# A change to a kernel

A Trainium2 kernel in raw Bass. Each change is traced through the code before it is run; then its result is given, and at the end why.

## The inputs

From the reference program:

~~~python
kernel_name = 'mk_xattn_ffn_d4_seqx_r8_3eec24'
~~~

The reference program's inputs, by name, type and shape:

~~~text
x: float32 [4, 256, 256]
ctx_2048: float32 [4, 1601, 256]
mask_BxS2_bk0: bool [4, 1601]
L0_ffn_gate_w: float32 [32, 256]
L0_ffn_w_gate_proj: float32 [32, 96, 256]
L0_ffn_w_up_proj: float32 [32, 96, 256]
L0_ffn_w_down_proj: float32 [32, 256, 96]
L1_xattn_decay: float32 []
L1_xattn_W_in: float32 [256, 256]
L1_xattn_b_in: float32 [256]
L1_xattn_W_out: float32 [256, 256]
L1_xattn_b_out: float32 [256]
L1_xattn_gamma: float32 [256]
L1_xattn_beta: float32 [256]
L1_ffn_gate_w: float32 [8, 256]
L1_ffn_router_bias: float32 [8]
L1_ffn_W1: float32 [8, 256, 176]
L1_ffn_W3: float32 [8, 256, 176]
L1_ffn_W2: float32 [8, 176, 256]
L1_ffn_sw1: float32 [352, 256]
L1_ffn_sw3: float32 [352, 256]
L1_ffn_sw2: float32 [256, 352]
L2_xattn_wq: float32 [256, 2048]
L2_xattn_wk: float32 [256, 512]
L2_xattn_wv: float32 [256, 512]
L2_xattn_wo: float32 [2048, 256]
L2_xattn_wk_ctx: float32 [256, 512]
L2_xattn_wv_ctx: float32 [256, 512]
L2_xattn_q_norm_w: float32 [128]
L2_xattn_k_norm_w: float32 [128]
L2_ffn_Wr: float32 [256, 4]
L2_ffn_br: float32 [4]
L2_ffn_Wg: float32 [4, 256, 1024]
L2_ffn_Wu: float32 [4, 256, 1024]
L2_ffn_Wd: float32 [4, 1024, 256]
L3_xattn_Wq: float32 [256, 256]
L3_xattn_Wk: float32 [256, 256]
L3_xattn_Wv: float32 [256, 256]
L3_ffn_w_gate: float32 [1024, 256]
L3_ffn_w_up: float32 [1024, 256]
L3_ffn_w_down: float32 [256, 1024]
~~~

## The kernel

This version passes the check below. Parts that the changes do not touch are left out, as marked.

~~~python
from contextlib import ExitStack
import numpy as np
import concourse.bass as bass
from concourse import mybir
F32 = mybir.dt.float32
F32R = mybir.dt.float32r
BF16 = mybir.dt.bfloat16
F16 = mybir.dt.float16
I32 = mybir.dt.int32
U8 = mybir.dt.uint8
ACT = mybir.ActivationFunctionType
ALU = mybir.AluOpType
AX = mybir.AxisListType
P = 128
B, S, D = 4, 256, 256
DC = D // P
TB = S // P
NT = B * TB
NTOK = B * S
M = 1601
MC = -(-M // P)
# ... lines 22 to 24 left out
LN_EPS = 1e-5
# ... lines 26 to 28 left out
MOE = {"L0": (32, 96, 0), "L1": (8, 176, 352)}
E2, F2 = 4, 1024
TILES2 = NT + E2 - 1
S_PAD = 2112
QH, KH, HD = 16, 4, 128
REP = QH // KH
H3, D3 = 32, 8
HG = 4
NG = H3 // HG
# ... lines 38 to 44 left out
class Steps:
    def __init__(self, sem):
        self.sem, self.base, self.done, self.i, self.per = sem, 0, 0, None, 0
    def then(self, engine, instruction):
        instruction.then_inc(self.sem, 1)
        self.done += 1
        value = self.base + self.done
        engine.wait_ge(self.sem, value if self.i is None else self.i * self.per + value)
# ... lines 53 to 57 left out
def program(nc, t, out):
    with ExitStack() as stack:
        def sem(name):
            return stack.enter_context(nc.semaphore(name))
# ... lines 62 to 66 left out
        def bank(n, width=BANK, at=0):
            return psum[:, n * BANK + at:n * BANK + at + width]
        x = sb("x", [P, NT, D])
        xn = sb("xn", [P, NT, D])
        xT = sb("xT", [P, DC, NTOK])
        ident = sb("ident", [P, P])
        identb = sb("identb", [P, P], BF16)
        identh = sb("identh", [P, P], F16)
        half_power = sb("half_power", [P, 2 * HD])
        zerob = sb("zerob", [1, BANK], BF16)
        ones = sb("ones", [P, P])
        stats = sb("stats", [P, NT, 6])
        mv = sb("mv", [P, NT, 2])
        veps = sb("veps", [P, NT])
        rstd = sb("rstd", [P, NT])
# ... lines 82 to 96 left out
        x_upd = sem("x_upd")
        ln_veps, ln_rstd = sem("ln_veps"), sem("ln_rstd")
        xn_done = sem("xn_done")
        xT_ps = sem("xT_ps")
        xT_cp = sem("xT_cp")
        later_consts, s_pland = sem("later_consts"), sem("s_pland")
        s_in = nc.dram_tensor("s_in_dram", (TILES2 * P, D), F32, kind="Internal").ap()
        s_out = nc.dram_tensor("s_out_dram", (TILES2 * P, D), F32, kind="Internal").ap()
        dve_steps = Steps(sem("dve_steps"))
# ... lines 106 to 108 left out
        UPDATES = [NT, NT, NT, NT, 2 * B * KH * TB, NT, B * NG, NT]
        X_AT = [sum(UPDATES[:k]) for k in range(len(UPDATES) + 1)]
# ... lines 111 to 118 left out
        def norm_vector(v, at, src):
            k = at["k"]
            for n in range(NT):
                ins = v.bn_stats(stats[:, n, :], src[:, n, :])
            dve_steps.then(v, ins)
            for n in range(NT):
                ins = v.bn_aggr(mv[:, n, :], stats[:, n, :])
            dve_steps.then(v, ins)
            v.tensor_scalar(veps[:, :], mv[:, :, 1], LN_EPS, None, ALU.add).then_inc(ln_veps, 1)
            v.wait_ge(ln_rstd, k + 1)
            for n in range(NT):
                v.tensor_scalar(xn[:, n, :], src[:, n, :], mv[:, n, 0:1], rstd[:, n:n + 1],
                                ALU.subtract, ALU.mult).then_inc(xn_done, 1)
        def norm_pool(g, at):
            g.wait_ge(ln_veps, at["k"] + 1)
            g.tensor_tensor(rstd[:, :], veps[:, :], half_power[:, 0:NT], ALU.pow).then_inc(ln_rstd, 1)
        def norm_tensor(pe, at):
            for n in range(NT):
                pe.wait_ge(xn_done, NT * at["k"] + n + 1)
                for c in range(DC):
                    last_t = pe.transpose(bank(2 * c + n // 4, P, (n % 4) * P),
                                          xn[:, n, c * P:(c + 1) * P], ident[:, :])
                if n % 4 == 3:
                    last_t.then_inc(xT_ps, 1)
        def norm_scalar(act, at):
            for q in range(4):
                hf, c = q // 2, q % 2
                act.wait_ge(xT_ps, at["ps"] + hf + 1)
                act.activation(xT[:, c, hf * HALF:(hf + 1) * HALF], bank(2 * c + hf),
                               ACT.Copy).then_inc(xT_cp, 1)
# ... lines 149 to 310 left out
        BLOCKS = [("L0", 0), ("L0", 1), ("L1", 0), ("L1", 1)]
        RUN_A = (0, 1, 2, 3)
        STAGES = list(MOE)
        FIRST = [sum(moe_chunks(name) for name, _ in BLOCKS[:k]) for k in range(len(BLOCKS) + 1)]
# ... lines 315 to 433 left out
        def moe_pool(g, run):
            norm_root(g, NORMS[run[0]][-1], 0)
            first, end = FIRST[run[0]], FIRST[run[-1] + 1]
# ... lines 437 to 485 left out
        def moe_scalar(act, run):
# ... lines 487 to 493 left out
            first, end = FIRST[run[0]], FIRST[run[-1] + 1]
# ... lines 495 to 749 left out
        def turn_weights(pe, k):
            name, _ = BLOCKS[k]
# ... lines 752 to 768 left out
        def moe_tensor(pe, run):
# ... lines 770 to 809 left out
            def down(m):
                k, s = block_of(m), m % 2
                begin, end = m == FIRST[k], m == FIRST[k + 1] - 1
# ... lines 813 to 822 left out
            first, end = FIRST[run[0]], FIRST[run[-1] + 1]
# ... lines 824 to 910 left out
        NS = len(STEPS)
# ... lines 912 to 961 left out
        def need(engine, semaphore, count):
            if not (isinstance(count, int) and count <= 0):
                engine.wait_ge(semaphore, count)
# ... lines 965 to 971 left out
        def l2_turns(engine, turn, steps=None):
# ... lines 973 to 1014 left out
        def l2x_pool(g_):
            def sums(g, c):
# ... lines 1017 to 1023 left out
                first = l2_p[(c - 1) % 3] if j == 1 else l2_acc[k]
# ... lines 1025 to 1028 left out
            def turn(g, slot, n):
                for c in range(NS):
                    at, step = ahead(c, 1, g, n)
                    if g is None and c == SECOND_HALF_AT[1]:
                        norm_root(g_, ATTENTION_NORMS[1], 1)
                    if at is not None:
                        sums(at, step)
                    if n is None:
                        continue
                    if c == 2:
                        g_.wait_ge(l2_qmsd, n + 1)
                        g_.tensor_tensor(l2_qrs[:, :], l2_qms[:, :], half_power[:, 0:U], ALU.pow).then_inc(l2_qrsd, 1)
                    for place, q in enumerate(GROUPS):
                        if c == KSQ_AT[q] + 1:
                            nb = min(4, KC - 4 * q)
                            g_.wait_ge(l2_kmsd, n * KG + (place + 1))
                            g_.tensor_tensor(l2_krs[:, q, 0:nb], l2_kms[:, q, 0:nb], half_power[:, 0:nb], ALU.pow).then_inc(l2_krsd, 1)
                            g_.wait_ge(l2_krsd, n * KG + (place + 1))
                            g_.tensor_tensor(l2_kn[place % 2][:, 0:nb, :], l2_kraw[place % 2][:, 0:nb, :],
                                             l2_krs[:, q, 0:nb].unsqueeze(2).to_broadcast([P, nb, HD]), ALU.mult)\
                                .then_inc(l2_knd, 1)
            l2_turns(g_, turn)
        def l2x_scalar(act):
# ... lines 1052 to 1054 left out
            def exp(g, c):
# ... lines 1056 to 1058 left out
                last = c - 3 if c >= 3 else NS - 2 + c if c < 2 else NS - 3
# ... lines 1060 to 1062 left out
                src = bank(c % 3)[0:r, :]
# ... lines 1064 to 1069 left out
            def turn(g, slot, n):
                new = 1 - slot
                for c in range(NS):
                    if n is not None and c < TB:
# ... lines 1074 to 1076 left out
                        src = bank(shared_bank(n, "project", c))
# ... lines 1078 to 1081 left out
                    elif n is not None and c < NPROJ:
# ... lines 1083 to 1090 left out
                        act.activation(l2_vhi[new][0:r, j, :], kv[0:r, HD:2 * HD], ACT.Copy).then_inc(l2_kvc, 1)
# ... lines 1092 to 1119 left out
                    for k in range(TB):
                        if c == QT_AT[k]:
                            act.wait_ge(l2_qT, n * TB + (k + 1))
                            act.activation(l2_qThi[new][:, k, :], bank(7), ACT.Copy).then_inc(l2_qTh, 1)
            l2_turns(act, turn)
            products(TURNS - 1, 1)
        def l2x_vector(v):
            v.wait_ge(x_upd, X_AT[4])
# ... lines 1128 to 1150 left out
            def add_out(g, k, half):
# ... lines 1152 to 1160 left out
                ins.then_inc(x_upd, 1)
# ... lines 1162 to 1171 left out
            def prepare(c, slot, n):
# ... lines 1173 to 1178 left out
                if TB <= c < NPROJ:
# ... lines 1180 to 1182 left out
                    v.tensor_tensor(l2_vlo[slot][0:r, j, :], bank(shared_bank(n, "project", c), 2 * HD)[0:r, HD:2 * HD],
                                    l2_vhi[slot][0:r, j, :].bitcast(F32), ALU.subtract).then_inc(l2_vl, 1)
# ... lines 1185 to 1201 left out
                if c == 6:
                    v.wait_ge(l2_qrsd, n + 1)
                    v.tensor_tensor(l2_q[:, :, :, :].rearrange("p k r n -> p (k r) n"),
                                    l2_qb[:, :, :, :].rearrange("p k r n -> p (k r) n"),
                                    l2_qrs[:, :].unsqueeze(2).to_broadcast([P, U, HD]), ALU.mult).then_inc(l2_qnd, 1)
# ... lines 1207 to 1230 left out
            def turn(g, slot, n):
                for c in range(NS):
                    at, step = ahead(c, 1, g, n)
                    if at is not None:
                        rest(at, step)
                    if g is None and c == SECOND_HALF_AT[0]:
                        norm_stats(v, x_rows, 1)
                    if g is None and c == SECOND_HALF_AT[2]:
                        attention_rows(v, 1)
                    if n is not None:
                        prepare(c, 1 - slot, n)
                        if c == TOP_AT:
                            tops(n, 0)
                        if c == M_AT:
                            shifts(n, 1 - slot, 0)
                    if g is not None:
                        if c == 0:
                            tops(g, 1)
                        if c == M1_AT:
                            shifts(g, slot, 1)
                        for k, turns_ago in ((0, 0), (1, 1)):
                            if isinstance(g, int) and g < turns_ago:
                                continue
                            if c == SUM_AT[k]:
                                inverse(g - turns_ago, k)
                            for half in range(2):
                                if c == Y_AT[k][half]:
                                    add_out(g - turns_ago, k, half)
# ... lines 1259 to 1262 left out
        def l2x_tensor(pe):
            def scores(g, slot, c):
# ... lines 1265 to 1271 left out
                last = c - 3 if c >= 3 else NS - 2 + c if c < 2 else NS - 3
                need(pe, l2_e, (g * (2 * NS) + 2 * (last + 1)) if c >= 3 else g * (2 * NS) + 2 * (last - NS + 1))
                dst = bank(c % 3)[0:even, :]
                keys = slice(a, a + even)
# ... lines 1276 to 1295 left out
            def sums(g, k):
                pe.wait_ge(l2_accd, g * NS + (TILE_END[k] + 1))
                if k == 1:
                    pe.wait_ge(x_upd, g * (2 * TB) + (X_AT[4] + 2))
# ... lines 1300 to 1302 left out
            def output(g, k, half):
# ... lines 1304 to 1307 left out
                else:
                    pe.wait_ge(x_upd, (g * TB + k) * 2 + (X_AT[4] + 1))
# ... lines 1310 to 1315 left out
            def maxima(g, k):
                pe.wait_ge(l2_top, g * TB + (k + 1))
                pe.transpose(bank(7, P)[0:REP, :], l2_mx[:, k * REP:(k + 1) * REP], ident[:, :]).then_inc(l2_mT, 1)
# ... lines 1319 to 1331 left out
            def search(slot, n, k, h, q):
                i = SEARCH.index((k, h, q))
                a, z = piece_cols(k, q)
                pe.wait_ge(l2_kTh, n * KG + (GROUPS.index(q) + 1))
# ... lines 1336 to 1342 left out
            def project(c, slot, n):
# ... lines 1344 to 1346 left out
                if c < NPROJ:
                    bank_free("project", c, n)
                    dst = bank(shared_bank(n, "project", c))
# ... lines 1350 to 1384 left out
            def turn(g, slot, n):
                for c in range(NS):
# ... lines 1387 to 1401 left out
                    if g is not None:
# ... lines 1403 to 1408 left out
                        if c == M1_AT:
                            if later:
                                pe.wait_ge(x_upd, g * (2 * TB) + X_AT[4])
# ... lines 1412 to 1446 left out
        s_yg = sb("s_yg", [P, NT, D], F32, top)
# ... lines 1448 to 1455 left out
        s_pos = sb("s_pos", [P, NT], I32, top)
# ... lines 1457 to 1465 left out
        (s_guland, s_dland, s_routing, s_routed, s_exp, s_scat, s_hd, s_yd, s_yland, s_got, ff_xTp, ff_xTd, ff_gu, ff_gd, ff_hTp,
         ff_hTd, ff_dn) = (sem(n) for n in (
# ... lines 1468 to 1479 left out
        def top_sync(sp):
# ... lines 1481 to 1487 left out
            sp.wait_ge(x_upd, X_AT[5])
            sp.dma_start(s_rw[:, :, :], t["L2_router"]).then_inc(s_pland, 16)
            sp.dma_start(s_rb[:, :], t["L2_rbias"].to_broadcast([P, E2])).then_inc(s_pland, 16)
            for e in range(E2):
                sp.dma_start(s_wd[:, e, :, :], t["L2_down"][:, e, :, :]).then_inc(s_dland, 16)
            sp.wait_ge(s_scat, 16 * NT)
            for n, (a, z) in enumerate(SX):
                sp.dma_start(s_xs[:, a:z, :], s_in[a * P:z * P, :].rearrange("(i p) d -> p i d", p=P)).then_inc(s_xland[n], 16)
            for i in range(TILES2):
                if i == TILES2 - 1:
                    first_sync(sp)
                sp.wait_ge(s_yd, i + 1)
                sp.dma_start(s_out[i * P:(i + 1) * P, :], s_xs[:, i, :]).then_inc(s_yland, 16)
        def top_pool(g):
            g.wait_ge(s_routed, 3)
            g.wait_ge(s_pland, 64)
            for n in range(NT):
                g.indirect_dma_start(s_in[:, :], bass.IndirectOffsetOnAxis(s_pos[:, n:n + 1], 0), xn[:, n, :], None)\
# ... lines 1506 to 1515 stand in the diff
            act.activation(s_a[:, :, :], s_log[:, :, :], ACT.Exp).then_inc(s_exp, 1)
            act.preload_act_table(ACT.Silu)
            def gate(i):
                for a in range(2):
                    act.wait_ge(ff_gu, 2 * i + a + 1)
                    act.activation(s_g[i % 2][:, a * HF:(a + 1) * HF], bank(a), ACT.Silu).then_inc(ff_gd, 1)
            gate(0)
            for i in range(TILES2):
                if i + 1 < TILES2:
                    gate(i + 1)
                need(act, ff_dn, i - 1)
# ... lines 1527 to 1530 left out
        def top_vector(v):
            v.wait_ge(x_upd, X_AT[5])
# ... lines 1533 to 1542 left out
            v.tensor_tensor(s_log[:, :, :], s_log[:, :, :], wide(s_max[:, :]), ALU.subtract).then_inc(s_routed, 1)
# ... lines 1544 to 1568 left out
            v.tensor_copy(s_pos[:, :], s_posf[:, :]).then_inc(s_routed, 1)
# ... lines 1570 to 1573 left out
            def turned(i):
                v.wait_ge(ff_xTp, i + 1)
                v.tensor_copy(s_xT[:, :, i * P:(i + 1) * P], bank(7, D).rearrange("p (c m) -> p c m", c=DC))\
                    .then_inc(ff_xTd, 1)
            def product(i):
                need(v, ff_hTp, 2 * (i - 1))
# ... lines 1580 to 1582 left out
                    v.tensor_tensor(s_h[i % 2][:, cols], bank(2 + a), s_g[i % 2][:, cols], ALU.mult).then_inc(s_hd, 1)
            turned(0)
            turned(1)
            product(0)
            for i in range(TILES2):
                if i + 1 < TILES2:
                    product(i + 1)
                if i + 2 < TILES2:
# ... lines 1591 to 1599 stand in the diff
            norm_tensor(pe, ln_top)
            pe.wait_ge(xT_cp, ln_top["cp_end"])
            pe.wait_ge(s_pland, 64)
            for n in range(NT):
                for c in range(DC):
                    mm = pe.matmul(bank(7, E2, n * E2), xT[:, c, n * P:(n + 1) * P], s_rw[:, c, :], start=(c == 0), stop=(c == DC - 1))
            mm.then_inc(s_routing, 1)
# ... lines 1607 to 1614 left out
            def turn(i):
                for n, (a, _) in enumerate(SX):
                    if i == a:
                        pe.wait_ge(s_xland[n], 16)
                need(pe, ff_xTd, i)
                for c in range(DC):
                    mm = pe.transpose(bank(7, P, c * P), s_xs[:, i, c * P:(c + 1) * P], ident[:, :])
                mm.then_inc(ff_xTp, 1)
# ... lines 1623 to 1644 left out
            for i in range(TILES2):
# ... lines 1646 to 1654 left out
                if i + 2 < TILES2:
                    turn(i + 2)
                if i == 0:
                    pe.wait_ge(s_dland, 16 * E2)
                down2(i)
        ln_l3x = norm_plan()
        l3 = ExitStack()
        W3 = 4 * D3
        N3 = MC + TB
        NP = NG // 2
        C3 = 2 * MC
# ... lines 1666 to 1671 stand in the diff
        FIRST_HALF, SECOND_HALF, SQUARES, POWER, PAIRS, TURN = (beside(at) for at in (0, 3, 4, 5, 12, 15))
        assert max(TURN) < STEPS3 - 3
        assert PT * (NP - 1) == MC - 1 and N3 - PT * (NP - 1) <= PT and N3 == 2 * NG - 1
        assert C3 % 2 == 0 and (2 * C3) % 4 == 0 and NP % 2 == 0
        def ring(i, c):
            return (i * C3 + c) % 4
        l3_wq = sb("l3_wq", [P, DC, D], F32, l3)
        l3_xb = sb("l3_xb", [P, DC, S], F32, l3)
        l3_v1 = sb("l3_v1", [P, MC, H3, D3], F32, l3)
        l3_kT1 = sb("l3_kT1", [P, NG, MC * P], F16, l3)
        l3_qT1 = sb("l3_qT1", [P, NG, HG, S], F16, l3)
        l3_vs = [sb(f"l3_vs{n}", [P, MC, HG, 32], F32, l3) for n in range(2)]
# ... lines 1684 to 1689 left out
        l3_v0 = sb("l3_v0", [P, MC, H3, D3], F32, l3)
# ... lines 1691 to 1695 left out
        l3_ct = [sb(f"l3_ct{m}", [P, DC, P], F32, l3) for m in range(PT)]
        l3_wkv = sb("l3_wkv", [P, DC, 2 * D], F32, l3)
        l3_raw = [sb(f"l3_raw{n}", [P, D], F32, l3) for n in range(PT)]
        l3_sq = sb("l3_sq", [P, D], F32, l3)
        l3_n = sb("l3_n", [P, D], F32, l3)
        l3_ms = [sb(f"l3_ms{n}", [P, H3], F32, l3) for n in range(PT)]
        l3_rs = [sb(f"l3_rs{n}", [P, H3], F32, l3) for n in range(PT)]
        l3_pairs = [sb(f"l3_pairs{n}", [P, H3, 4, D3], F16, l3) for n in range(2)]
# ... lines 1704 to 1709 stand in the diff
             "l3_od l3_oT").split())
        def l3_steps(step):
# ... lines 1712 to 1722 stand in the diff
            part, k = slice(n * W3, (n + 1) * W3), t - MC
            return l3_qT0[part, :, n, k * P:(k + 1) * P], turned_bank(t).rearrange("p (g m) -> p g m", g=NG)[part, :, :]
        def l3_tile(sp, b, j, m):
            sp.dma_start(l3_ct[m][:, :, :], t["ctx_tiles"][b, bass.ds(j, 1)].rearrange("o p c m -> p (o c) m"))\
                .then_inc(l3_cland[m], 16)
        def first_sync(sp):
            sp.wait_ge(ff_gu, 2 * TILES2)
            sp.dma_start(l3_wkv[:, :, :], t["L3_kv"]).then_inc(l3_wland, 16)
            for m in range(PT):
# ... lines 1732 to 1883 stand in the diff
            def stage(b, n, before):
                need(g, l3_vsd, n + b * NG)
                g.wait_ge(l3_pv, before)
                g.tensor_tensor(l3_none2[:, :], half_power[:, 0:1], half_power[:, 0:1], ALU.mult)
                g.tensor_copy(l3_vs[n % 2][:, :, :, 0:D3], l3_v[b % 2][:, :, n * HG:(n + 1) * HG, :]).then_inc(l3_vsd, 1)
            def power(new, q):
                g.wait_ge(l3_msd, new * N3 + q + 1)
                g.tensor_tensor(l3_rs[q % PT][:, :], l3_ms[q % PT][:, :], half_power[:, 0:H3], ALU.pow).then_inc(l3_rsd, 1)
            def step(b, new, s):
# ... lines 1893 to 1897 left out
                elif j == 0 and new is not None:
                    g.wait_ge(l3_kvd, 2 * (new * N3 + MC))
# ... lines 1900 to 1903 left out
        def l3x_scalar(act):
            first_scalar(act)
            def pair(b, i, odd):
                for c in range(C3):
                    act.wait_ge(l3_s, i * (2 * C3) + (b * (NP * C3) + odd * C3 + c + 1))
                    act.activation(l3_p[ring(odd, c)][:, :], psum[:, (c % 2) * 2 * BANK:(c % 2 + 1) * 2 * BANK], ACT.Exp,
                                   scale=float(D3) ** -0.5).then_inc(l3_e, 1)
            for b in range(B):
                with act.Fori(0, NP // 2) as i:
                    for odd in range(2):
# ... lines 1914 to 1920 stand in the diff
                raw = l3_raw[m][:, :]
                v.wait_ge(l3_kv, k + 1)
                if q < MC:
                    v.tensor_copy(raw, bank(6, D)).then_inc(l3_kvd, 1)
                    v.tensor_copy(l3_v[new % 2][:, q, :, :], heads(bank(6, D, D))).then_inc(l3_kvd, 1)
                else:
                    v.tensor_copy(raw, bank(6, D)).then_inc(l3_kvd, 2)
                v.wait_ge(l3_kvd, k * 2 + 2)
                dve_steps.then(v, v.tensor_tensor(l3_sq[:, :], raw, raw, ALU.mult))
                dve_steps.then(v, v.tensor_reduce(l3_ms[m][:, :], heads(l3_sq[:, :]), AX.X, ALU.add))
                v.tensor_scalar(l3_ms[m][:, :], l3_ms[m][:, :], 1.0 / D3, RMS_EPS, ALU.mult, ALU.add)\
                    .then_inc(l3_msd, 1)
            def pairs(new, q):
                m = q % PT
                v.wait_ge(l3_rsd, new * N3 + q + 1)
                norm = heads(l3_n[:, :])
                dve_steps.then(v, v.tensor_tensor(norm, heads(l3_raw[m][:, :]),
                                                  l3_rs[m][:, :].unsqueeze(2).to_broadcast([P, H3, D3]), ALU.mult))
                both = norm.unsqueeze(2).to_broadcast([P, H3, 2, D3])
                dst = l3_pairs[q % 2]
                hi, lo = (dst[:, :, 0::2, :], dst[:, :, 1::2, :]) if q < MC else (dst[:, :, 0:2, :], dst[:, :, 2:4, :])
                dve_steps.then(v, v.tensor_copy(hi, both))
                v.tensor_tensor(lo, both, hi, ALU.subtract).then_inc(l3_pd, 1)
            def turned(new, q):
                v.wait_ge(l3_T, new * N3 + q + 1)
                v.memset(l3_none[:, :], 0.0)
                src = bank(7).bitcast(F16).rearrange("p (g m) -> p g m", g=NG)
                if q < MC:
                    ins = v.tensor_copy(l3_kT[new % 2][:, :, q * P:(q + 1) * P], src)
                else:
                    k = q - MC
                    for n in range(HG):
                        part = slice(n * W3, (n + 1) * W3)
                        ins = v.tensor_copy(l3_qT[new % 2][part, :, n, k * P:(k + 1) * P], src[part, :, :])
                ins.then_inc(l3_Td, 1)
            def gather(b, n):
                cols = n % 2 * S
                v.wait_ge(l3_pv, b * STEPS3 + (n + 1) * MC)
                dve_steps.then(v, v.tensor_copy(l3_o[n % 2][:, :], bank(4, S, cols)))
                v.tensor_tensor(l3_o[n % 2][:, :], bank(5, S, cols), l3_o[n % 2][:, :], ALU.add).then_inc(l3_od, 1)
            def add_out(b, n):
                v.wait_ge(l3_oT, b * NG + n + 1)
                got = bank(7, TB * P).rearrange("p (k h d) -> p k h d", k=TB, h=HG)
                dve_steps.then(v, v.reciprocal(l3_rec[:, :, :], got[:, :, :, D3]))
                dve_steps.then(v, v.tensor_tensor(l3_y[:, :, :, :], got[:, :, :, 0:D3],
                                                  l3_rec[:, :, :].unsqueeze(3).to_broadcast([P, TB, HG, D3]), ALU.mult))
                row = x[:, b * TB:(b + 1) * TB, n * (HG * D3):(n + 1) * (HG * D3)]
                v.tensor_tensor(row, row, l3_y[:, :, :, :].rearrange("p k h d -> p k (h d)"), ALU.add).then_inc(x_upd, 1)
# ... lines 1969 to 1974 stand in the diff
                    turned(new, TURN[s - 1])
                if j == OUT_AT and done[0] >= 0:
                    add_out(*done)
                if b == B - 1 and j == OUT_AT and n % 2:
                    f3_early(v, n // 2, 0)
                elif b == B - 1 and j == OUT_AT and n:
                    f3_early(v, n // 2 - 1, 1)
                if new is not None:
                    if s in SQUARES:
                        squares(new, SQUARES[s])
                    if s in PAIRS:
                        pairs(new, PAIRS[s])
# ... lines 1987 to 1990 left out
        def l3x_tensor(pe):
            first_tensor(pe)
            def project(new, q, half):
                k, m = new * N3 + q, q % PT
                context = q < MC
                if half == 0:
                    if context:
                        pe.wait_ge(l3_cland[m], 16 * (new * len(range(m, MC, PT)) + q // PT + 1))
# ... lines 1999 to 2004 left out
                if half == DC - 1:
                    mm.then_inc(l3_kv, 1)
            def turn(b, new, q, s):
                k = new * N3 + q
                pe.wait_ge(l3_pd, k + 1)
                pe.wait_ge(l3_Td, k)
                pe.wait_ge(x_upd, b * NG + (s - OUT_AT) // MC + X_AT[6])
                src = l3_pairs[q % 2][:, :, :, :].rearrange("p h a d -> p (h a d)")
                for n in range(NG):
                    mm = pe.transpose(bank(7).bitcast(F16)[:, n * P:(n + 1) * P], src[:, n * P:(n + 1) * P], identh[:, :])
                mm.then_inc(l3_T, 1)
            def scores(b, s):
# ... lines 2017 to 2022 stand in the diff
                        rows = slice(a * 2 * W3, (a + 1) * 2 * W3)
                        queries = l3_qT[b % 2][rows, n, 2 * a:2 * a + 2, :].rearrange("p h s -> p (h s)")
                        mm = pe.matmul(bank(s % 2 * 2 + a)[r:r + 32, :],
                                       l3_kT[b % 2][rows, n, j * P + r:j * P + r + 32], queries, start=True, stop=True)
                mm.then_inc(l3_s, 1)
            def values(b, s):
                n, j = s // MC, s % MC
                if j == 0:
                    pe.wait_ge(l3_vsd, b * NG + n + 1)
                    need(pe, l3_od, b * NG + n)
                pe.wait_ge(l3_e, b * STEPS3 + s + 1)
                for h in range(HG):
# ... lines 2035 to 2039 left out
            def output(b, n):
                pe.wait_ge(l3_od, b * NG + n + 1)
                pe.wait_ge(x_upd, b * NG + n + X_AT[6])
                if b + 1 < B:
                    pe.wait_ge(l3_Td, (b + 1) * N3 + sum(1 for at in TURN if at < (n + 1) * MC + OUT_AT))
                for k in range(TB):
                    mm = pe.transpose(bank(7, P, k * P), l3_o[n % 2][:, k * P:(k + 1) * P], ident[:, :])
                mm.then_inc(l3_oT, 1)
            def step(b, new, s):
                n, j = s // MC, s % MC
                done = (b, n - 1) if n else (b - 1, NG - 1)
                if s + 2 < STEPS3:
                    scores(b, s + 2)
                elif new is not None:
                    scores(new, s + 2 - STEPS3)
# ... lines 2055 to 2060 stand in the diff
                    if s in TURN:
                        turn(b, new, TURN[s], s)
                    if s in FIRST_HALF:
                        project(new, FIRST_HALF[s], 0)
                    if s in SECOND_HALF:
                        project(new, SECOND_HALF[s], 1)
            scores(0, 0)
            scores(0, 1)
# ... lines 2069 to 2088 left out
        (f3_wsumd, f3_wtot, f3_wqd, f3_xqd, f3_hread, f3_hsd, f3_hqd) = (sem(n) for n in (
            "f3_wsumd f3_wtot f3_wqd f3_xqd f3_hread f3_hsd f3_hqd").split())
        ROOTS = ATTENTION_NORMS[-1] + 1
        BEFORE_LAST = (B - 1) * TB
        def f3_stats(v, first, end):
# ... lines 2094 to 2099 left out
            v.tensor_scalar(veps[:, first:end], mv[:, first:end, 1], LN_EPS, None, ALU.add).then_inc(h_ve, 1)
        def f3_root(g, part):
            first, end = (0, BEFORE_LAST) if part == 0 else (BEFORE_LAST, NT)
            g.wait_ge(h_ve, ROOTS + part + 1)
            g.tensor_tensor(rstd[:, first:end], veps[:, first:end], half_power[:, 0:end - first], ALU.pow).then_inc(h_rs, 1)
        def f3_rows(v, part, first, end):
            v.wait_ge(h_rs, ROOTS + part + 1)
# ... lines 2107 to 2121 left out
        def f3_turned(v, b, at):
            v.wait_ge(ff_xTp, TILES2 + b + 1)
            v.tensor_scalar(f3_xT[:, :, b * S:(b + 1) * S], bank(at).rearrange("p (c s) -> p c s", c=DC), MAGIC, None,
                            ALU.subtract).then_inc(ff_xTd, 1)
        def f3_ternary(v, n):
            dve_steps.then(v, v.tensor_scalar(f3_w[n], f3_w[n], f3_wr[:, n:n + 1], MAGIC, ALU.mult, ALU.add))
            dve_steps.then(v, v.tensor_scalar(f3_w[n], f3_w[n], MAGIC - 1, MAGIC + 1, ALU.max, ALU.min))
            v.wait_ge(l3_vsd, (B - 1) * NG)
            v.tensor_scalar(f3_wq[n], f3_w[n], MAGIC, None, ALU.subtract).then_inc(f3_wqd, 1)
        def f3_early(v, i, half):
            if (i, half) == (0, 0):
                v.wait_ge(x_upd, X_AT[6] + (B - 1) * NG)
# ... lines 2134 to 2175 left out
        def l3f_sync(sp):
# ... lines 2177 to 2179 left out
            for b in range(B):
                sp.wait_ge(x_upd, X_AT[7] + (b + 1) * TB)
# ... lines 2182 to 2185 left out
        def l3f_vector(v):
# ... lines 2187 to 2200 left out
            def add_rows(n):
                v.wait_ge(ff_dn, TILES2 + n + 1)
                v.scalar_tensor_tensor(x[:, n, :], bank(6 + n % 2, D), f3_hd[:, n:n + 1], x[:, n, :], ALU.mult, ALU.add)\
                    .then_inc(x_upd, 1)
            v.wait_ge(x_upd, X_AT[7])
# ... lines 2206 to 2216 left out
        def l3f_scalar(act):
            act.preload_act_table(ACT.Silu)
            act.wait_ge(x_upd, X_AT[7])
# ... lines 2220 to 2225 left out
            for n in range(NT):
# ... lines 2227 to 2231 left out
                for a in range(2):
                    act.wait_ge(ff_hTp, 2 * (TILES2 + n) + a + 1)
                    act.activation(f3_hT[n % 2][:, a * FC // 2:(a + 1) * FC // 2, :].rearrange("p c n -> p (c n)"), bank(4 + a),
                                   ACT.Copy, bias=-MAGIC).then_inc(ff_hTd, 1)
# ... lines 2236 to 2273 left out
        def _(sp):
# ... lines 2275 to 2282 left out
        def _(g):
# ... lines 2284 to 2294 left out
        def _(act):
# ... lines 2296 to 2305 left out
        def _(v):
# ... lines 2307 to 2315 left out
        def _(pe):
# ... lines 2317 to 2324 left out
def kernel(**inputs):
# ... lines 2326 to 2346 left out
    e0, h0, _ = MOE["L0"]
# ... lines 2348 to 2405 left out
    for name, value in data.items():
        value = _np.ascontiguousarray(value)
# ... lines 2408 to 2415 left out
~~~

## The check

Each version is built for the chip and then run in the instruction-level simulator with its race detector on. The run must end, and the outputs must be finite and agree with the reference within bounds. A version can fail by a data race, a semaphore race, a deadlock, NaN or inf, wrong values, a read of memory that it has not written, or a refusal by the build. The simulator fills memory that was never written with NaN and refuses most reads of bytes that still belong to an earlier tile.

## Change 1, to the kernel above

~~~diff
--- before.py
+++ after.py
@@ -1506,10 +1506,6 @@
                     .then_inc(s_scat, 16)
             g.wait_ge(ff_gu, 2 * TILES2)
             g.memset(l3_qT0[:, :, :, :].rearrange("p g h s -> p (g h s)").bitcast(F32), 0.0).then_inc(l3_init, 1)
-            g.wait_ge(s_yland, 16 * TILES2)
-            for n in range(NT):
-                g.indirect_dma_start(s_yg[:, n, :], None, s_out[:, :], bass.IndirectOffsetOnAxis(s_pos[:, n:n + 1], 0))\
-                    .then_inc(s_got, 16)
         def top_scalar(act):
             act.preload_act_table(ACT.Exp)
             act.wait_ge(s_routed, 1)
@@ -1591,9 +1587,16 @@
                     turned(i + 2)
                 v.wait_ge(ff_dn, i + 1)
                 v.tensor_copy(s_xs[:, i, :], bank(6, D)).then_inc(s_yd, 1)
-        def combine(v):
-            v.wait_ge(s_got, 16 * NT)
-            for n in range(NT):
+        def gather_rows(g, first, end):
+            for n in range(first, end):
+                g.indirect_dma_start(s_yg[:, n, :], None, s_out[:, :], bass.IndirectOffsetOnAxis(s_pos[:, n:n + 1], 0))\
+                    .then_inc(s_scat if n < TB else s_got, 16)
+        def combine(v, first, end):
+            if first == 0:
+                v.wait_ge(s_scat, 16 * (NT + TB))
+            else:
+                v.wait_ge(s_got, 16 * (NT - TB))
+            for n in range(first, end):
                 v.scalar_tensor_tensor(x[:, n, :], s_yg[:, n, :], s_w[:, n:n + 1], x[:, n, :], ALU.mult, ALU.add).then_inc(x_upd, 1)
         def top_tensor(pe):
             pe.wait_ge(x_upd, X_AT[5])
@@ -1666,6 +1669,7 @@
         PT = 4
         STEPS3 = NG * MC
         OUT_AT = 2
+        REST_TURN = [5, 8, 11]
         APART = 6
         def beside(at):
             return {q * APART + at: q for q in range(N3)}
@@ -1704,6 +1708,7 @@
         l3_v, l3_kT, l3_qT = [l3_v0, l3_v1], [l3_kT0, l3_kT1], [l3_qT0, l3_qT1]
         l3.close()
         l3_cland = sems("l3_cland", PT)
+        l3_hid, l3_qd = sem("l3_hid"), sem("l3_qd")
         (l3_xland, l3_wland, l3_init, l3_kv, l3_kvd, l3_msd, l3_rsd, l3_pd, l3_T, l3_Td, l3_vsd, l3_s, l3_e, l3_pv,
          l3_od, l3_oT) = (sem(n) for n in (
              "l3_xland l3_wland l3_init l3_kv l3_kvd l3_msd l3_rsd l3_pd l3_T l3_Td l3_vsd l3_s l3_e l3_pv "
@@ -1712,11 +1717,40 @@
             for b in range(B):
                 for s in range(STEPS3):
                     step(b, b + 1 if b + 1 < B else None, s)
-        KEY_BANKS, TURN_BANKS, QUERY_BANKS = (0, 1, 2, 3), (7, 5), (4, 6)
-        def source(t):
-            return bank(KEY_BANKS[t % PT] if t < MC else QUERY_BANKS[t - MC], 2 * D)
+        KEY_BANKS, TURN_BANKS, NORM_BANK, QUERY_BANK = (0, 1, 2, 3), (7, 5), 6, 4
+        ORDER = [*range(MC - PT), *range(MC, N3), *range(MC - PT, MC)]
+        QUERIES_AT = ORDER.index(MC)
+        COMBINE_AT, NORM_AT, REST_AT = 3, 5, 7
+        LN_K, LN_PS, LN_CP = ln_l3x["k"], ln_l3x["ps"], ln_l3x["cp"]
+        REST_ROUNDS = NT // TB - 1
+        LN_CP_END = LN_CP + DC + REST_ROUNDS
+        def source(p):
+            t = ORDER[p]
+            return bank(KEY_BANKS[p % PT], 2 * D) if t < MC else bank(QUERY_BANK, D, (t - MC) * D)
         def turned_bank(t):
-            return bank(TURN_BANKS[t % 2]).bitcast(F16)
+            return bank(TURN_BANKS[t % 2] if t < MC else (NORM_BANK, QUERY_BANK)[t - MC]).bitcast(F16)
+        def rows_stats(v, first, end):
+            for n in range(first, end):
+                ins = v.bn_stats(stats[:, n, :], x[:, n, :])
+            dve_steps.then(v, ins)
+            for n in range(first, end):
+                ins = v.bn_aggr(mv[:, n, :], stats[:, n, :])
+            dve_steps.then(v, ins)
+            v.tensor_scalar(veps[:, first:end], mv[:, first:end, 1], LN_EPS, None, ALU.add).then_inc(ln_veps, 1)
+        def rows_root(g, part, first, end):
+            g.wait_ge(ln_veps, LN_K + part + 1)
+            g.tensor_tensor(rstd[:, first:end], veps[:, first:end], half_power[:, 0:end - first], ALU.pow).then_inc(ln_rstd, 1)
+        def rows_norm(v, part, first, end):
+            v.wait_ge(ln_rstd, LN_K + part + 1)
+            for n in range(first, end):
+                v.tensor_scalar(xn[:, n, :], x[:, n, :], mv[:, n, 0:1], rstd[:, n:n + 1], ALU.subtract, ALU.mult)\
+                    .then_inc(xn_done, 1)
+        def rows_turn(pe, part, at):
+            pe.wait_ge(xn_done, NT * LN_K + (part + 1) * TB)
+            for k in range(TB):
+                for c in range(DC):
+                    mm = pe.transpose(bank(at, P, c * S + k * P), xn[:, part * TB + k, c * P:(c + 1) * P], ident[:, :])
+            mm.then_inc(xT_ps, 1)
         def l3_heads(ap):
             return ap.rearrange("p (h d) -> p h d", d=D3)
         def query_part(t, n):
@@ -1732,152 +1766,189 @@
                 l3_tile(sp, 0, m, m)
         def first_scalar(act):
             act.preload_act_table(ACT.Sqrt)
-            def square(t):
-                act.wait_ge(l3_kv, t + 1)
-                need(act, l3_msd, t - PT + 1)
-                act.activation(l3_raw[t % PT][:, :], source(t)[:, 0:D], ACT.Square).then_inc(l3_kvd, 1 if t < MC else 2)
-            def value(t):
-                act.activation(l3_v0[:, t, :, :].rearrange("p h d -> p (h d)"), source(t)[:, D:2 * D], ACT.Copy).then_inc(l3_kvd, 1)
-            def root(t):
-                act.wait_ge(l3_msd, t + 1)
-                need(act, l3_pd, t - PT + 1)
-                act.activation(l3_rs[t % PT][:, :], l3_ms[t % PT][:, :], ACT.Sqrt).then_inc(l3_rsd, 1)
-            def keys(t):
-                act.wait_ge(l3_T, t + 1)
+            def square(p):
+                query = ORDER[p] >= MC
+                act.wait_ge(l3_kv, QUERIES_AT + TB if query else p + 1)
+                need(act, l3_msd, p - PT + 1)
+                act.activation(l3_raw[p % PT][:, :], source(p)[:, 0:D], ACT.Square).then_inc(l3_kvd, 2 if query else 1)
+            def value(p):
+                act.activation(l3_v0[:, ORDER[p], :, :].rearrange("p h d -> p (h d)"), source(p)[:, D:2 * D], ACT.Copy)\
+                    .then_inc(l3_kvd, 1)
+            def root(p):
+                act.wait_ge(l3_msd, p + 1)
+                need(act, l3_hid, p - PT + 1)
+                act.activation(l3_rs[p % PT][:, :], l3_ms[p % PT][:, :], ACT.Sqrt).then_inc(l3_rsd, 1)
+            def keys(p):
+                t = ORDER[p]
+                act.wait_ge(l3_T, p + 1)
                 act.activation(l3_kT0[:, :, t * P:(t + 1) * P], turned_bank(t).rearrange("p (g m) -> p g m", g=NG), ACT.Copy)\
-                    .then_inc(l3_Td, 1)
-            for t in range(MC):
-                square(t)
-                value(t)
-                if t >= 1:
-                    root(t - 1)
-                if t >= PT:
-                    keys(t - PT)
-            root(MC - 1)
-            for t in range(MC - PT, MC):
-                keys(t)
-            norm_scalar(act, ln_l3x)
-            for t in range(MC, N3):
-                square(t)
-            for t in range(MC, N3):
-                root(t)
-            act.wait_ge(l3_init, 1)
-            act.wait_ge(l3_T, N3 - 1)
-            for n in range(HG):
-                dst, src = query_part(N3 - 2, n)
-                ins = act.activation(dst, src, ACT.Copy)
-            ins.then_inc(l3_Td, 1)
+                    .then_inc(l3_Td, 1 if t < MC - 1 else 1 + TB)
+            def queries(p):
+                act.wait_ge(l3_init, 1)
+                act.wait_ge(l3_T, p + 1)
+                for n in range(HG):
+                    dst, src = query_part(ORDER[p], n)
+                    ins = act.activation(dst, src, ACT.Copy)
+                ins.then_inc(l3_qd, 1)
+            def turned(p):
+                if ORDER[p] < MC:
+                    keys(p)
+                elif ORDER[p] == MC:
+                    queries(p)
+            for p in range(N3):
+                if p == QUERIES_AT - 1:
+                    act.wait_ge(xT_ps, LN_PS + 1)
+                    for c in range(DC):
+                        act.activation(xT[:, c, 0:S], bank(NORM_BANK, S, c * S), ACT.Copy).then_inc(xT_cp, 1)
+                square(p)
+                if ORDER[p] < MC:
+                    value(p)
+                if p >= 1:
+                    root(p - 1)
+                if p >= PT:
+                    turned(p - PT)
+            root(N3 - 1)
+            for p in range(N3 - PT, N3):
+                turned(p)
             act.preload_act_table(ACT.Exp)
         def first_vector(v):
-            def mean(t):
-                v.wait_ge(l3_kvd, 2 * t + (1 if t < MC else 2))
-                need(v, l3_rsd, t - PT + 1)
-                ms = l3_ms[t % PT][:, :]
-                dve_steps.then(v, v.tensor_reduce(ms, l3_heads(l3_raw[t % PT][:, :]), AX.X, ALU.add))
+            def mean(p):
+                v.wait_ge(l3_kvd, 2 * p + (2 if ORDER[p] >= MC else 1))
+                need(v, l3_rsd, p - PT + 1)
+                ms = l3_ms[p % PT][:, :]
+                dve_steps.then(v, v.tensor_reduce(ms, l3_heads(l3_raw[p % PT][:, :]), AX.X, ALU.add))
                 dve_steps.then(v, v.tensor_scalar(ms, ms, 1.0 / D3, RMS_EPS, ALU.mult, ALU.add))
                 v.reciprocal(ms, ms).then_inc(l3_msd, 1)
-            def pairs(t):
-                v.wait_ge(l3_rsd, t + 1)
-                need(v, l3_pd, t)
-                need(v, l3_T, t - 1)
-                norm = l3_heads(l3_n[:, :])
-                dve_steps.then(v, v.tensor_tensor(norm, l3_heads(source(t)[:, 0:D]),
-                                                  l3_rs[t % PT][:, :].unsqueeze(2).to_broadcast([P, H3, D3]), ALU.mult))
-                both = norm.unsqueeze(2).to_broadcast([P, H3, 2, D3])
-                dst = l3_pairs[t % 2]
-                hi, lo = (dst[:, :, 0::2, :], dst[:, :, 1::2, :]) if t < MC else (dst[:, :, 0:2, :], dst[:, :, 2:4, :])
-                dve_steps.then(v, v.tensor_copy(hi, both))
-                v.tensor_tensor(lo, both, hi, ALU.subtract).then_inc(l3_pd, 1)
-            for t in range(MC):
-                mean(t)
-                if t >= 1:
-                    pairs(t - 1)
-                if t == COMBINE_AT:
-                    combine(v)
-                    v.wait_ge(x_upd, X_AT[6])
-                    norm_vector(v, ln_l3x, x)
-            pairs(MC - 1)
-            for t in range(MC, N3):
-                mean(t)
-            for t in range(MC, N3):
-                pairs(t)
+            def pairs(p):
+                v.wait_ge(l3_rsd, p + 1)
+                need(v, l3_pd, p - 1)
+                need(v, l3_T, p - 1)
+                hi, _, norm, both = pair_parts(p)
+                dve_steps.then(v, v.tensor_tensor(norm, l3_heads(source(p)[:, 0:D]),
+                                                  l3_rs[p % PT][:, :].unsqueeze(2).to_broadcast([P, H3, D3]), ALU.mult))
+                v.tensor_copy(hi, both).then_inc(l3_hid, 1)
+            for p in range(N3):
+                mean(p)
+                if p >= 1:
+                    pairs(p - 1)
+                if p == COMBINE_AT + 1:
+                    combine(v, 0, TB)
+                    v.wait_ge(x_upd, X_AT[5] + TB)
+                    rows_stats(v, 0, TB)
+                if p == NORM_AT + 1:
+                    rows_norm(v, 0, 0, TB)
+                if p == REST_AT + 1:
+                    combine(v, TB, NT)
+            pairs(N3 - 1)
+            last = QUERIES_AT + 1
             v.wait_ge(l3_init, 1)
-            v.wait_ge(l3_T, N3)
+            v.wait_ge(l3_T, last + 1)
             for n in range(HG):
-                dst, src = query_part(N3 - 1, n)
+                dst, src = query_part(ORDER[last], n)
                 ins = v.tensor_copy(dst, src)
-            ins.then_inc(l3_Td, 1)
+            ins.then_inc(l3_qd, 1)
+        def pair_parts(p):
+            norm = l3_heads((l3_n, l3_sq)[p % 2][:, :])
+            both = norm.unsqueeze(2).to_broadcast([P, H3, 2, D3])
+            dst = l3_pairs[p % 2]
+            if ORDER[p] < MC:
+                return dst[:, :, 0::2, :], dst[:, :, 1::2, :], norm, both
+            return dst[:, :, 0:2, :], dst[:, :, 2:4, :], norm, both
         def first_pool(g):
-            g.wait_ge(x_upd, X_AT[6])
-            norm_pool(g, ln_l3x)
-            for n in range(2):
+            def low(p):
+                g.wait_ge(l3_hid, p + 1)
+                hi, lo, _, both = pair_parts(p)
+                g.tensor_tensor(lo, both, hi, ALU.subtract).then_inc(l3_pd, 1)
+            def ones_at(n):
                 pool_steps.then(g, g.memset(l3_vs[n][:, :, :, :], 0.0))
                 pool_steps.then(g, g.memset(l3_vs[n][:, 0:MC - 1, :, D3:D3 + 1], 1.0))
                 for a in range(0, ML, 64):
                     z = min(a + 64, ML)
                     pool_steps.then(g, g.memset(l3_vs[n][a:z, MC - 1, :, D3:D3 + 1], 1.0))
-                if n == 0:
-                    g.wait_ge(l3_kvd, 2 * MC)
-                    g.tensor_copy(l3_vs[0][:, :, :, 0:D3], l3_v0[:, :, 0:HG, :]).then_inc(l3_vsd, 1)
+            low(0)
+            g.wait_ge(s_yland, 16 * TILES2)
+            gather_rows(g, 0, TB)
+            low(1)
+            gather_rows(g, TB, TB + 2)
+            low(2)
+            gather_rows(g, TB + 2, TB + 4)
+            low(3)
+            gather_rows(g, TB + 4, NT)
+            rows_root(g, 0, 0, TB)
+            for p in range(PT, N3):
+                low(p)
+                if p == QUERIES_AT:
+                    ones_at(0)
+            g.wait_ge(x_upd, X_AT[6])
+            ones_at(1)
+            g.wait_ge(l3_kvd, 2 * N3)
+            g.tensor_copy(l3_vs[0][:, :, :, 0:D3], l3_v0[:, :, 0:HG, :]).then_inc(l3_vsd, 1)
+            rows_root(g, 1, TB, NT)
             g.memset(l3_qT[1][:, :, :, :].rearrange("p g h s -> p (g h s)").bitcast(F32), 0.0).then_inc(l3_init, 1)
         def first_tensor(pe):
             pe.wait_ge(l3_wland, 16)
             pe.wait_ge(s_hd, 2 * TILES2)
-            def context(t):
+            def context(p):
+                t = ORDER[p]
                 pe.wait_ge(l3_cland[t % PT], 16 * (t // PT + 1))
-                if t >= PT:
-                    pe.wait_ge(l3_kvd, 2 * (t - PT + 1))
-                    pe.wait_ge(l3_pd, t - PT + 1)
+                if p >= PT:
+                    pe.wait_ge(l3_kvd, 2 * (p - PT + 1))
+                    pe.wait_ge(l3_hid, p - PT + 1)
                 for c in range(DC):
-                    mm = pe.matmul(source(t), l3_ct[t % PT][:, c, :], l3_wkv[:, c, :], start=(c == 0), stop=(c == DC - 1))
+                    mm = pe.matmul(source(p), l3_ct[t % PT][:, c, :], l3_wkv[:, c, :], start=(c == 0), stop=(c == DC - 1))
                 mm.then_inc(l3_kv, 1)
-            def turn(t):
-                pe.wait_ge(l3_pd, t + 1)
+            def queries(p):
+                k = ORDER[p] - MC
+                if k == 0:
+                    pe.wait_ge(xT_cp, LN_CP + DC)
+                    pe.wait_ge(l3_wland, 32)
+                for c in range(DC):
+                    mm = pe.matmul(source(p), xT[:, c, k * P:(k + 1) * P], l3_wq[:, c, :], start=(c == 0), stop=(c == DC - 1))
+                mm.then_inc(l3_kv, 1)
+            def turn(p):
+                t = ORDER[p]
+                pe.wait_ge(l3_pd, p + 1)
                 if t < 2:
                     pe.wait_ge(ff_xTd, TILES2)
                     pe.wait_ge(ff_hTd, 2 * TILES2)
-                else:
+                elif t < MC:
                     pe.wait_ge(l3_Td, t - 1)
-                src = l3_pairs[t % 2][:, :, :, :].rearrange("p h a d -> p (h a d)")
+                elif t == N3 - 1:
+                    pe.wait_ge(l3_hid, p + 1)
+                src = l3_pairs[p % 2][:, :, :, :].rearrange("p h a d -> p (h a d)")
                 for n in range(NG):
                     mm = pe.transpose(turned_bank(t)[:, n * P:(n + 1) * P], src[:, n * P:(n + 1) * P], identh[:, :])
                 mm.then_inc(l3_T, 1)
-            for t in range(MC):
-                context(t)
-                if t >= PT - 1:
-                    turn(t - PT + 1)
-            for t in range(MC - PT + 1, MC):
-                turn(t)
-            pe.wait_ge(l3_kvd, 2 * MC)
-            norm_tensor(pe, ln_l3x)
-            pe.wait_ge(xT_cp, ln_l3x["cp_end"])
-            pe.wait_ge(l3_wland, 32)
-            pe.wait_ge(s_yd, TILES2)
-            for t in range(MC, N3):
-                k = t - MC
-                for c in range(DC):
-                    mm = pe.matmul(source(t)[:, 0:D], xT[:, c, k * P:(k + 1) * P], l3_wq[:, c, :], start=(c == 0), stop=(c == DC - 1))
-                mm.then_inc(l3_kv, 1)
-            for t in range(MC, N3):
-                turn(t)
-        COMBINE_AT = 6
+            for p in range(N3):
+                if ORDER[p] < MC:
+                    context(p)
+                else:
+                    queries(p)
+                if p == QUERIES_AT - 2:
+                    pe.wait_ge(s_yd, TILES2)
+                    rows_turn(pe, 0, NORM_BANK)
+                if p >= PT - 1:
+                    turn(p - PT + 1)
+            for p in range(N3 - PT + 1, N3):
+                turn(p)
         def l3x_sync(sp):
             for b in range(B):
                 if b:
                     sp.wait_ge(l3_kv, b * N3)
                     for m in range(PT):
                         l3_tile(sp, b, m, m)
+                else:
+                    sp.wait_ge(s_yland, 16 * TILES2)
+                    sp.dma_start(l3_wq[:, :, :], t["L3_q"]).then_inc(l3_wland, 16)
                 with sp.Fori(0, NP - 2) as i:
                     for m in range(PT):
                         sp.wait_ge(l3_kv, i * PT + (b * N3 + m + 1))
                         l3_tile(sp, b, i * PT + (PT + m), m)
                 sp.wait_ge(l3_kv, b * N3 + (MC - PT))
                 l3_tile(sp, b, MC - 1, 0)
-                if b == 0:
-                    sp.wait_ge(x_upd, X_AT[6])
-                    sp.dma_start(l3_wq[:, :, :], t["L3_q"]).then_inc(l3_wland, 16)
-                    sp.wait_ge(xT_cp, ln_l3x["cp_end"])
-                else:
+                if b == 1:
+                    sp.wait_ge(xT_cp, LN_CP_END)
+                if b:
                     sp.dma_start(l3_xb[:, :, :], xT[:, :, b * S:(b + 1) * S]).then_inc(l3_xland, 16)
         def l3x_pool(g):
             first_pool(g)
@@ -1914,7 +1985,6 @@
                         pair(b, i, odd)
         def l3x_vector(v):
             first_vector(v)
-            v.wait_ge(l3_init, 2)
             heads = l3_heads
             def squares(new, q):
                 k, m = new * N3 + q, q % PT
@@ -1969,6 +2039,17 @@
             def step(b, new, s):
                 n, j = s // MC, s % MC
                 done = (b, n - 1) if n else (b - 1, NG - 1)
+                if b == 0 and s == 0:
+                    v.wait_ge(x_upd, X_AT[6])
+                    rows_stats(v, TB, NT)
+                if b == 0 and s == OUT_AT + 1:
+                    v.wait_ge(l3_init, 2)
+                if b == 0 and s == OUT_AT:
+                    rows_norm(v, 1, TB, NT)
+                if b == 0 and s in REST_TURN:
+                    part = REST_TURN.index(s) + 1
+                    v.wait_ge(xT_ps, LN_PS + part + 1)
+                    v.tensor_copy(xT[:, :, part * S:(part + 1) * S], bank(7).rearrange("p (c m) -> p c m", c=DC)).then_inc(xT_cp, 1)
                 if j == 0 and done[0] >= 0:
                     gather(*done)
                 if new is not None and s - 1 in TURN:
@@ -2017,6 +2098,7 @@
                 n, j = s // MC, s % MC
                 if s == 0:
                     pe.wait_ge(l3_Td, (b + 1) * N3)
+                    pe.wait_ge(l3_qd, TB)
                 need(pe, l3_e, b * STEPS3 + s - 1)
                 for r in range(0, P, 32):
                     for a in range(2):
@@ -2055,6 +2137,10 @@
                 values(b, s)
                 if j == OUT_AT and done[0] >= 0:
                     output(*done)
+                if b == 0 and s in REST_TURN:
+                    part = REST_TURN.index(s) + 1
+                    pe.wait_ge(xT_cp, LN_CP + DC + part - 1)
+                    rows_turn(pe, part, 7)
                 if new is None:
                     f3_beside(pe, n // 2, n % 2 * MC + j)
                 else:
~~~

### Trace

1. Diff, in order.
- `top_pool` loses the `s_yland` wait and eight gathers.
- `gather_rows`/`combine` split by rows. Rows 0-1 count on `s_scat`, rows 2-7 on `s_got`.
- `REST_TURN`, `l3_hid` and `l3_qd` are new.
- `ORDER`, `NORM_BANK`, `QUERY_BANK` and the `rows_*` helpers are new. They touch `ln_veps`, `ln_rstd`, `xn_done`, `xT_ps` and bank 6 or 7.
- `first_scalar`, `first_vector`, `first_pool` and `first_tensor` are reordered by p. Pool now computes `lo`.
- `l3x_sync` moves the `l3_wq` load to the start of b = 0 behind `s_yland`. The `xT_cp` wait moves to b = 1.
- `l3x_vector`, its `step`, `scores` and the tensor `step` finish norm rows 2-7 inside block 0.

2. Constants. MC = 13, N3 = 15, NT = 8, TB = 2, PT = 4, TILES2 = 11. `ORDER` = 0..8, 13, 14, 9..12, and `QUERIES_AT` = 9. X_AT[5] = 96 and X_AT[6] = 104.

3. `s_scat`. Eight scatters give 128, and `sp.wait_ge(s_scat, 16 * NT)` takes 128. Can a gather help meet that? Pool issues gathers only after `s_yland` = 176, which follows that wait on sync. `combine(0,TB)` waits 160, all ten increments. `s_got` waits 96, all six. Both waits need every increment.

4. Context tiles. The sync loop waits `l3_kv` 1..4 for tiles 4-7, 5..8 for tiles 8-11, then 9 for tile 12. Positions 0..8 are contexts 0..8, so each slot's former tile has been multiplied. The waits stay true under the new order.

5. Key banks. p = 11 takes bank 3 (last user p = 7; waits kvd 16, hid 8). p = 12 takes bank 0 (user p = 8; kvd 18, hid 9). p = 13 and 14 take banks 1 and 2, whose users were p = 5 and 6. `l3_kvd` gains 2 at every p, 30 in all, matching `2 * N3`. No overlap.

6. Query banks. p = 9 and 10 write bank 4 columns 0-255 and 256-511. Does ACT read bank 4 while PE writes it? `square` waits kv `QUERIES_AT + TB` = 11, so both matmuls are done. Turn of t = 14 overwrites bank 4 after hid 11, which follows both normalising reads. Turn of t = 13 uses bank 6; its norm data was copied before `xT_cp` LN_CP + 2, awaited by `queries`.

7. Turn banks. Even t use bank 7, odd t bank 5, with `l3_Td` at t - 1. Key copies run in t order, so copy t - 2 is done. Td totals 12 + 3 = 15; `scores` at b = 0 waits 15 and `l3_qd` 2, covering the DVE and ACT query copies.

8. Deadlock check. DVE at p = 4 does `pairs(3)` (pd 2, T 2), then `combine(0,TB)`. Pool has done low(0), gathers 0-1 and low(1), needing hid 2 from `pairs(1)`. PE's turn(1) at p = 4 needs pd 2. Low(3) needs hid 4, given by `pairs(3)`. `rows_root` part 0 then needs the veps from p = 4. DVE at p = 6 has `pairs(5)` needing pd 4 and T 4; turn(3) is at PE p = 6. `rows_norm` follows, PE turns the rows at p = 7, and ACT copies them at p = 8. ACT at p = 9 waits kv 11; PE reaches `queries(10)` after turn(6), which needs Td 5 from `keys(4)` at ACT p = 8. Progress holds. At the tail Pool waits kvd 30, then veps LN_K + 2 from DVE step 0; DVE waits the rstd only at step 2, so this also moves.

9. Pair buffers. `need(v, l3_T, p - 1)` frees `l3_pairs[p%2]`, and `need(v, l3_pd, p - 1)` frees the `l3_n`/`l3_sq` of p - 2 that Pool reads. Both hold at p = 2 (T 1, pd 1) and at p = 14 (13, 13).

10. Rest of the norm. Parts 1-3 turn into bank 7 at s = 5, 8, 11. PE waits xT_cp LN_CP + 2, +3, +4; DVE waits xT_ps LN_PS + 2, +3, +4. The first `turn` into bank 7 is at s = 15. The `l3_xb` load waits LN_CP + 5, which is the total.

11. `l3_wland`. In `first_sync`, `sp.dma_start(l3_wkv...).then_inc(l3_wland, 16)` is issued after `ff_gu` 22. PE takes `pe.wait_ge(l3_wland, 16)` before its first context matmul. The `l3_wq` load, on the same semaphore, used to follow `sp.wait_ge(x_upd, X_AT[6])`. X_AT[6] needed `combine` after mean(6), hence `l3_kvd`, hence PE matmuls issued after that wait on 16. That chain put the second increment after the first wait.

12. Now sync issues `l3_wq` after `sp.wait_ge(s_yland, 16 * TILES2)`. Does that imply `l3_wkv` landed or PE passed its wait? `s_yland` counts only the `s_out` stores. Those need `s_yd`, made by DVE from `down2` products, which precede `first_tensor`. Nothing there waits on `l3_wland`. Can queue order close it? Trainium skill, "DMA: Bandwidth & Descriptors": completion is not FIFO per issuing engine, and two DMAs in flight on one semaphore can meet a wait before the first has fully landed. The wait at 16 can thus be met by increments of both loads, with part of `l3_wkv` missing. No printed line closes this. The 32 wait for `l3_wq` counts both loads and is sound.

13. Space reuse. `l3_wq` is now written before X_AT[6]. Whether it shares bytes with `s_yg` (8192 bytes, `top` stack) depends on allocation lines left out; this stays open.

14. Weighing. The unordered pair of increments against the wait at 16 is fixed by program structure. PE reaches that wait first on any schedule, and a check of semaphore order should report it. A possible overlay of `l3_wq` on `s_yg` would be a data race, but rests on unseen lines. The forecast is a semaphore race on `l3_wland`.

Verdict before the run: it fails with a semaphore race (chance of passing: 17 in 100).

### Result

The version passed the check. It also gave the right result on a Trainium2 chip.

## Why change 1 passed

A near version deadlocked:

~~~text
DeadlockException: Deadlock detected!
simulate(): machine quiescent with 43 timeline(s) still parked — deadlock:
  core 0 I-1801: parked on SemWait { wait: SyncWait { sync_type: semaphore, id: 103, ant_name: Some("ln_veps"), wait_mode: sem_ge_imm, wait_value: Some(4), wait_reg: None }, receive_overhead_ns: 35 }
  core 0 I-22534: parked on SemWait { wait: SyncWait { sync_type: semaphore, id: 105, ant_name: Some("xn_done"), wait_mode: sem_ge_imm, wait_value: Some(20), wait_reg: None }, receive_overhead_ns: 29 }
~~~

From that version to this one:

~~~diff
--- before.py
+++ after.py
@@ -1986,5 +1986,4 @@
         def l3x_vector(v):
             first_vector(v)
-            v.wait_ge(l3_init, 2)
             heads = l3_heads
             def squares(new, q):
@@ -2044,5 +2043,7 @@
                     v.wait_ge(x_upd, X_AT[6])
                     rows_stats(v, TB, NT)
-                if b == 0 and s == 2:
+                if b == 0 and s == OUT_AT + 1:
+                    v.wait_ge(l3_init, 2)
+                if b == 0 and s == OUT_AT:
                     rows_norm(v, 1, TB, NT)
                 if b == 0 and s in REST_TURN:
~~~

The near version broke by a cycle between DVE and Pool at the start of block 0. In `first_pool`, `rows_root(g, 1, TB, NT)` stands before the `l3_qT[1]` memset that brings `l3_init` to 2. That root waits for `ln_veps`, which DVE raises in `rows_stats(v, TB, NT)` at `s == 0`.

The near version put `v.wait_ge(l3_init, 2)` before step 0. DVE waited for the memset, Pool for DVE's statistics. The message fits: `ln_veps` at 4 is `LN_K + part + 1` with `LN_K` = 2 and part 1. `xn_done` at 20 is `NT * LN_K + (part + 1) * TB` = 16 + 4, the PE waiting for rows that DVE never normalised.

Here the wait stands at `s == OUT_AT + 1`, after statistics (0) and `rows_norm` (2). It still precedes the first DVE write to `l3_qT[1]`, which comes after the query positions 13 and 14 late in the block. The rule, that a wait must not precede the work its increment depends on, comes from the code and the message.

The trace in hindsight. Step 12 is wrong: "No printed line closes this." On queue order it considered only the completion order of the two loads. In `top_sync`, `first_sync(sp)` runs at `i == TILES2 - 1`, before the last `s_out` store, and all are on the sync queue. `sp.wait_ge(s_yland, 16 * TILES2)` needs all 176, so every increment of that store. It covers 128 partitions, hence 16 engines, and the Trainium skill ("DMA: Bandwidth & Descriptors") says each increment lands only after every earlier write from its engine. So on the chip the `l3_wkv` data and its 16 increments have landed before `l3_wq` is issued. Step 12's claim that increments of both loads can meet the wait at 16 therefore falls, and so does step 14, which calls the pair unordered and forecasts a semaphore race from it. What kept the detector from reporting the pair is not shown.

Step 11's old `x_upd` chain was therefore not the only protection. Step 8 reached the right place, "DVE waits the rstd only at step 2", but never placed the `l3_init` wait against `rows_root` and the memset. The open `s_yg` overlay of step 13 raised no race in this run.

To carry over. When a deferred part of a norm is split across engines, list every wait before the producer's statistics and check that none needs an increment queued behind the consumer. Before calling two DMAs on one semaphore unordered on the chip, look for a full-count wait on a later 16-engine DMA of the same queue between them.
